# A change to a kernel

A Trainium2 kernel in raw Bass. Each change is traced through the code before it is run; then its result is given, and at the end why.

## The inputs

From the reference program:

~~~python
kernel_name = 'mk_flamingo_gated_d2_seqx_r4_0f6c3f'
~~~

The reference program's inputs, by name, type and shape:

~~~text
x: float32 [4, 1024, 256]
ctx_1024: float32 [4, 77, 256]
g_xattn: float32 [2]
g_ffn: float32 [2]
L0_xattn_wq: float32 [256, 256]
L0_xattn_bq: float32 [256]
L0_xattn_wk: float32 [256, 256]
L0_xattn_bk: float32 [256]
L0_xattn_wv: float32 [256, 256]
L0_xattn_bv: float32 [256]
L0_xattn_wo: float32 [256, 256]
L0_xattn_bo: float32 [256]
L0_ffn_w1_w: float32 [1024, 256]
L0_ffn_w1_s: float32 [1024]
L0_ffn_w2_w: float32 [1024, 256]
L0_ffn_w2_s: float32 [1024]
L0_ffn_h1_w: float32 [1024, 1024]
L0_ffn_h1_s: float32 [1024]
L0_ffn_h2_w: float32 [1024, 1024]
L0_ffn_h2_s: float32 [1024]
L0_ffn_w3_w: float32 [256, 1024]
L0_ffn_w3_s: float32 [256]
L1_xattn_ln_scale: float32 [256]
L1_xattn_ln_bias: float32 [256]
L1_xattn_Wq: float32 [256, 512]
L1_xattn_Wkv: float32 [256, 1024]
L1_xattn_Wo: float32 [512, 256]
L1_ffn_Wq: float32 [256, 512]
L1_ffn_Wkv: float32 [256, 1024]
L1_ffn_Ws: float32 [256, 8]
L1_ffn_Wo: float32 [8, 64, 256]
L1_ffn_bo: float32 [8, 256]
~~~

## The kernel

This version passes the check below. Parts that the changes do not touch are left out, as marked.

~~~python
from contextlib import ExitStack, contextmanager
import concourse.bass as bass
from concourse import mybir
F32 = mybir.dt.float32
F32R = mybir.dt.float32r
I32 = mybir.dt.int32
ALU = mybir.AluOpType
ACT = mybir.ActivationFunctionType
AX = mybir.AxisListType
P = 128
D = 256
DC = D // P
# ... lines 13 to 48 left out
def rsqrt_guess(own, eng, var, v_eps, half, y):
    own.step(eng.tensor_scalar(v_eps, var, EPS, None, ALU.add))
    own.link(eng.tensor_scalar(half, v_eps, -0.5, None, ALU.mult))
    own.step(eng.tensor_scalar(y.bitcast(I32), v_eps.bitcast(I32), 1, None, ALU.logical_shift_right))
def newton(own, eng, half, y, t):
    for _ in range(3):
        own.step(eng.tensor_tensor(t, y, y, ALU.mult))
        own.step(eng.tensor_tensor(t, t, half, ALU.mult))
        own.step(eng.tensor_scalar(t, t, 1.5, None, ALU.add))
        own.step(eng.tensor_tensor(y, y, t, ALU.mult))
def cross_attention(nc, ident, gate, x_src, x_dst, ctxT, wqT, wkT, wvT, woT, bias, ln2, H, tag):
    B, _, S = ctxT.shape
# ... lines 61 to 78 left out
    with semaphores(nc, tag) as sem, ExitStack() as ctx:
# ... lines 80 to 137 left out
        e_xt, e_q, e_s, e_t, e_pv, e_rt, e_o, e_k, e_v = (sem(n) for n in (
# ... lines 139 to 145 left out
        t_hi, t_lo = sem("t_hi"), sem("t_lo")
# ... lines 147 to 213 left out
        def _(pe):
# ... lines 215 to 256 left out
            def p_transpose(T, t, half):
                pe.wait_ge(a_exp, T + 1)
                for g in range(G // 2 * half, G // 2 * (half + 1)):
                    u = G * T + g
                    if not (isinstance(u, int) and u < 2):
                        pe.wait_ge(t_lo, u - 1)
# ... lines 263 to 266 left out
            def pv(n, par, part):
                if part == 0:
                    pe.wait_ge(t_lo, G * (2 * n + 1) + G // 2)
                elif part == 2:
                    pe.wait_ge(t_lo, G * (2 * n + 2))
                for h in range(H // 4 * part, H // 4 * (part + 1)):
                    c, j = divmod(h, HC)
                    for i, (v, a) in enumerate(split_passes(vpad, pt)):
                        mm = pe.matmul(ps_o[:, c, :], v[:, h * P:(h + 1) * P], a[:, par, h, :],
                                       start=j == 0 and i == 0, stop=j == HC - 1 and i == 2)
                if part == 3:
                    mm.then_inc(e_pv, 1)
# ... lines 279 to 307 left out
            def body(b, first):
                for p in range(PB):
# ... lines 310 to 329 left out
                    if one_before:
# ... lines 331 to 335 left out
                        pv(n - 1, (p - 1) % 2, 0)
# ... lines 337 to 340 left out
                    if one_before:
                        pv(n - 1, (p - 1) % 2, 1)
# ... lines 343 to 356 left out
                    if one_before:
                        pv(n - 1, (p - 1) % 2, 2)
                    p_transpose(T, 0, 1)
                    if one_before:
                        pe.wait_ge(qt_raw, n + 2)
                        r_transpose(n - 1)
                        pv(n - 1, (p - 1) % 2, 3)
# ... lines 364 to 370 left out
            pv(n - 1, (n - 1) % 2, 0)
            p_transpose(2 * n - 1, 1, 1)
            pv(n - 1, (n - 1) % 2, 1)
            pe.wait_ge(rt_copied, n - 1)
            out_proj(n - 2)
            pv(n - 1, (n - 1) % 2, 2)
            pe.wait_ge(d_fin, n - 1)
            r_transpose(n - 1)
            pv(n - 1, (n - 1) % 2, 3)
# ... lines 380 to 382 left out
        def _(act):
# ... lines 384 to 427 left out
            def v_parts(b, n):
                act.wait_ge(vt_raw, b + 1)
                if n is not None:
                    act.wait_ge(e_pv, n)
# ... lines 432 to 434 left out
            def prob_hi(T, par, t, half):
                for g in range(G // 2 * half, G // 2 * (half + 1)):
# ... lines 437 to 466 left out
            def body(b, first):
                for p in range(PB):
# ... lines 469 to 471 left out
                    if one_before:
                        if not first or p >= 3:
                            act.wait_ge(e_pv, n - 2)
# ... lines 475 to 483 left out
                    if two_before:
                        act.wait_ge(e_pv, n - 1)
# ... lines 486 to 615 left out
        def _(dve):
# ... lines 617 to 678 left out
            def prob_lo(T, par, t, half):
                for g in range(G // 2 * half, G // 2 * (half + 1)):
                    dve.wait_ge(t_hi, G * T + g + 1)
                    cols = slice(t * TOK, (t + 1) * TOK)
                    dve.tensor_tensor(pt[1][0:S, par, 4 * g:4 * g + 4, cols],
                                      ps_t[0:S, g % 2, :].rearrange("s (h q) -> s h q", h=4),
                                      pt[0][0:S, par, 4 * g:4 * g + 4, cols], ALU.subtract).then_inc(t_lo, 1)
# ... lines 686 to 693 left out
            def normalize(n):
                dve.wait_ge(e_pv, n + 1)
# ... lines 696 to 736 left out
            def body(b, first):
                for p in range(PB):
# ... lines 739 to 745 left out
                    if one_before:
                        if not first or p >= 3:
                            dve.wait_ge(e_pv, n - 2)
# ... lines 749 to 757 left out
                    if two_before:
                        residual(n - 2, (p - 2) % RING, b + p // 2)
                        dve.wait_ge(e_pv, n - 1)
# ... lines 761 to 804 left out
def feed_forward(nc, ident, gate, x_src, x_dst, fw, w, scales, s3, exact, tag):
# ... lines 806 to 815 left out
    with semaphores(nc, tag) as sem, ExitStack() as ctx:
# ... lines 817 to 870 left out
        def _(pe):
# ... lines 872 to 889 left out
            def body(b, u_, i_, first):
# ... lines 891 to 913 left out
                for half in range(2):
                    if half == 0 and not first:
                        pe.wait_ge(d_y, 2 * b)
                    for t in range(2 * half, 2 * half + 2):
# ... lines 918 to 996 left out
        def _(dve):
# ... lines 998 to 1017 left out
            def body(b, u_, i, first):
# ... lines 1019 to 1025 left out
                                             in1=silu[:, j % 2, :], op0=ALU.mult, op1=ALU.mult).then_inc(a_raw, 1)
                    if j:
                        a_low(b, j - 1)
                a_low(b, HC - 1)
                for u in range(U):
                    if exact:
                        dve.wait_ge(u_hi, U * b + u + 1)
                        dst = (hb if u < HC else ha)[1][:, u % HC, :]
                        hi = (hb if u < HC else ha)[0][:, u % HC, :]
                        dve.tensor_tensor(dst, raw[:, u % 2, :], hi, ALU.subtract).then_inc(u_lo, 1)
                    if u == HC // 2:
                        ln_stats(b + 1, 1 - u_, i + 1 if u_ == 0 else i + 2)
                for half in range(2):
                    t = slice(2 * half, 2 * half + 2)
                    dve.wait_ge(e_y, 2 * b + half + 1)
                    if not first:
                        dve.wait_ge(d_y, 2 * b + half - 1)
                    own.step(dve.tensor_tensor(y[:, half, :, :], ps_y[:, t, :], spread(s3[:, :].unsqueeze(1), 1, 2), ALU.mult))
                    dve.scalar_tensor_tensor(out=x[:, u_, t, :], in0=y[:, half, :, :], scalar=gate, in1=x[:, u_, t, :],
                                             op0=ALU.mult, op1=ALU.add).then_inc(d_y, 1)
            own.clear()
            blocks(dve, body, own)
def self_attention(nc, ident, gate, x_src, x_dst, wq_src, wk_src, wv_src, ws_src, wo_src, bo_src, B, H, topk):
    N = x_src.shape[0] // B
    NT = N // TOK
    KC = N // P
    HD = wq_src.shape[1]
    dh = HD // H
    CP = H // 2
    PT_ = NT // 2
    SLOTS = H * NT
    UNITS = SLOTS // 2
    PS = 2 * NT
    SCALE = float(dh) ** -0.5
    assert dh == 64 and N == 1024 and DC == 2
    xb_src = x_src.rearrange("(b t p) d -> b p t d", b=B, p=P)
    xb_dst = x_dst.rearrange("(b t p) d -> b p t d", b=B, p=P)
    xp_src = x_src.rearrange("(b q t p) d -> b q p t d", b=B, t=2, p=P)
    items = []
# ... lines 1065 to 1071 stand in the diff
    items += [(2, "h", 0), (3, "h", 1), (13, "x", 0), (14, "g", 0), (15, "x", 1), (PS + 4, "g", 1),
              (PS + 13, "x", 2), (PS + 14, "g", 2), (PS + 15, "x", 3), (2 * PS + 4, "g", 3)]
    items.sort(key=lambda i: i[0])
    items += [(SLOTS + i, "r", (CP - 1, i)) for i in range(2)] + [(SLOTS + 2 + i, "o", i) for i in range(PT_)]
    AT = {}
    for m, (slot, _, _) in enumerate(items):
        assert slot not in AT
        AT[slot] = m
    M = len(items)
    READS_ACT = ("k", "q", "v", "x", "g", "h")
    READS_DVE = ("k", "q", "v", "r", "o")
    ln_at = {1: 0, 8: 1, PS + 1: 2, PS + 8: 3}
    def count(kinds, m):
        return sum(kind in kinds for _, kind, _ in items[:m])
    ACT_M, DVE_M = count(READS_ACT, M), count(READS_DVE, M)
    R_M = 2 * CP
    with semaphores(nc, "E") as sem, ExitStack() as ctx:
        def sb(name, shape, dt=F32):
            return ctx.enter_context(nc.sbuf_tensor(f"E_{name}", shape, dt))
        xp = sb("xp", [P, 2, 2, D])
        stats = sb("stats", [P, 2, 6])
        mv = sb("mv", [P, 2, 2, 2])
        rs = sb("rs", [P, 2, 4, 2])
        xn = sb("xn", [P, 2, 2, D])
        xt = sb("xt", [P, DC, N])
        xb = xt[:, :, :].rearrange("p k n -> p (k n)").rearrange("p (t d) -> p t d", d=D)
        xt_part = [sb("xt_hi", [P, DC, N], F32R), sb("xt_lo", [P, DC, N], F32R)]
        w_raw = sb("w_raw", [P, 3, DC, P])
        wq = [sb("wq_hi", [P, DC, 2, P], F32R), sb("wq_lo", [P, DC, 2, P], F32R)]
        wk = [sb("wk_hi", [P, DC, P], F32R), sb("wk_lo", [P, DC, P], F32R)]
        wv = [sb("wv_hi", [P, DC, P], F32R), sb("wv_lo", [P, DC, P], F32R)]
        wo = [sb("wo_hi", [P, CP, D], F32R), sb("wo_lo", [P, CP, D], F32R)]
        ws = sb("ws", [P, DC, H])
        bo = sb("bo", [H, D])
        kk = sb("kk", [P, 2, 2, N], F32R)
        qq = [sb("q_hi", [P, 2, 2, N], F32R), sb("q_lo", [P, 2, 2, N], F32R)]
        vv = sb("vv", [P, 2, KC, 2, P], F32R)
        prob = sb("prob", [P, 2, N])
        pt = [sb("pt_hi", [P, 2, KC, PAIR], F32R), sb("pt_lo", [P, 2, KC, PAIR], F32R)]
# ... lines 1111 to 1118 left out
        o_part = [sb("o_hi", [P, CP, N], F32R), sb("o_lo", [P, CP, N], F32R)]
        logit = sb("logit", [P, NT, H])
        score = sb("score", [P, NT, H])
        before, equal = (wwide[:, :, :, :].rearrange("p n t w -> p (n t w)")[:, i * NT * H * H:(i + 1) * NT * H * H]
                         .rearrange("p (t i j) -> p t i j", i=H, j=H) for i in range(2))
        rank = sb("rank", [P, NT, H])
        one = sb("one", [P, 1])
        lower = sb("lower", [P, H, H])
        chosen = sb("chosen", [P, NT, H])
        chosenT = sb("chosenT", [H, NT, TOK])
        ps_s = ctx.enter_context(nc.psum_tensor("E_ps_s", [P, 2, N], F32))
        ps_t = ctx.enter_context(nc.psum_tensor("E_ps_t", [P, 2, 4, TOK], F32))
        ps_o = ctx.enter_context(nc.psum_tensor("E_ps_o", [P, 2, PAIR], F32))
        ps_m = ctx.enter_context(nc.psum_tensor("E_ps_m", [P, 512], F32))
        w_in, xb_in, xb_out, small = sem("w_in"), sem("xb_in"), sem("xb_out"), sem("small")
        wo_in, xb_free = sem("wo_in"), sem("xb_free")
        xp_in = [sem("xp_in0"), sem("xp_in1")]
        w_hi, w_lo, wo_hi, wo_lo = sem("s_w_hi"), sem("s_w_lo"), sem("s_wo_hi"), sem("s_wo_lo")
        stat, ln = sem("stat"), sem("ln")
        c_hi, c_lo = sem("convert_hi"), sem("convert_lo")
        e_s, e_t, e_pv, e_m = sem("pe_s"), sem("pe_t"), sem("pe_pv"), sem("pe_item")
        m_act, m_dve = sem("item_act"), sem("item_dve")
        d_max, a_exp, t_hi, t_lo = sem("max"), sem("exp"), sem("t_hi"), sem("t_lo")
        o_other, o_sum, d_wgt, p_wide = sem("o_other"), sem("o_sum"), sem("wgt"), sem("wide")
        o_hi, o_lo = sem("s_o_hi"), sem("s_o_lo")
        a_gate, d_chosen, e_chosenT, a_chosenT, s_lower = (sem(n) for n in (
            "a_gate", "chosen_done", "pe_chosenT", "a_chosenT", "lower_made"))
        batch_done = sem("batch_done")
        pre_pe, pre_act, pre_hi, pre_dve = sem("pre_pe"), sem("pre_act"), sem("pre_hi"), sem("pre_dve")
        own_v, own_a, own_p = sem("own_v"), sem("own_a"), sem("own_p")
        def batches(eng, body, own=None, waits=True):
            if own:
                own.clear()
            with eng.Fori(0, B) as b:
                if waits:
                    eng.wait_ge(batch_done, b + 1)
                body(b)
                if own:
                    own.clear()
# ... lines 1158 to 1164 stand in the diff
                       + [("v", (n,)) for n in range(2)])
        block = ctx.enter_context(nc.Block())
        @block.sync
        def _(sp):
            def load_w(c):
                for i, w in enumerate((wq_src, wk_src, wv_src)):
                    sp.dma_start(w_raw[:, i, :, :], w[:, c * P:(c + 1) * P].rearrange("(k p) n -> p k n", p=P)
                                 ).then_inc(w_in, 16)
            def load_xp(b, q):
                sp.dma_start(xp[:, q % 2, :, :], xp_src[b, q]).then_inc(xp_in[q % 2], 16)
            for q in range(2):
                load_xp(0, q)
            load_w(0)
            sp.dma_start(ws[:, :, :], ws_src.rearrange("(k p) n -> p k n", p=P)).then_inc(small, 16)
            sp.dma_start(bo[:, :], bo_src).then_inc(small, 16)
            for q in range(2, PT_):
                sp.wait_ge(ln, q - 1)
                load_xp(0, q)
            sp.dma_start(wo_raw, wo_src.rearrange("(c p) n -> p c n", p=P)).then_inc(wo_in, 16)
            def body(b, ahead):
                sp.wait_ge(batch_done, b + 1)
                for c in range(CP):
                    sp.wait_ge(w_lo, CP * b + c + 1)
                    load_w((c + 1) % CP)
                    if c < 2:
                        for q in (2 * c, 2 * c + 1):
                            sp.wait_ge(ln, PT_ * b + PT_ + q - 1)
                            load_xp(ahead, q)
                sp.wait_ge(c_lo, PT_ * b + 2 * PT_)
                sp.dma_start(xb, xb_src[b]).then_inc(xb_in, 16)
                for q in range(PT_):
                    sp.wait_ge(m_dve, DVE_M * b + DVE_M - PT_ + q + 1)
                    sp.dma_start(xb_dst[b][:, 2 * q:2 * q + 2, :], xb[:, 2 * q:2 * q + 2, :]).then_inc(xb_out, 16)
                sp.wait_ge(xb_out, 16 * PT_ * b + 16 * PT_)
                sp.sem_inc(xb_free, 1)
            sp.sem_inc(xb_free, 1)
            with sp.Fori(0, B - 1) as b:
                body(b, b + 1)
            body(B - 1, 0)
        @block.tensor
        def _(pe):
            def item(m, b):
                slot, kind, arg = items[m]
                if m:
                    prev = items[m - 1][1]
                    if prev in READS_DVE:
                        pe.wait_ge(m_dve, DVE_M * b + count(READS_DVE, m))
                    else:
                        pe.wait_ge(m_act, ACT_M * b + count(READS_ACT, m))
                run(kind, arg, b).then_inc(e_m, 1)
            def run(kind, arg, b):
                if kind in "kqv":
                    c = arg[0]
                    if arg[1:] in ((0,), (0, 0)) and kind == "k":
                        pe.wait_ge(w_hi, CP * b + c + 2)
                        pe.wait_ge(w_lo, CP * b + c + 2)
                        if c == CP - 1:
                            pe.wait_ge(c_hi, PT_ * b + 2 * PT_)
                            pe.wait_ge(c_lo, PT_ * b + 2 * PT_)
                    return {"k": k_proj, "q": q_proj, "v": v_proj}[kind](*arg[1:])
                if kind == "x":
                    return x_transpose(arg, PT_ * b + PT_ + arg + 1)
# ... lines 1227 to 1242 left out
                for t in range(2):
# ... lines 1244 to 1248 left out
                    for c in range(CP):
                        for a, w in split_passes(o_part, wo):
                            i += 1
                            mm = pe.matmul(out, a[:, c, cols], w[:, c, :], start=False, stop=i == 3 * CP)
# ... lines 1253 to 1257 left out
                        at = k * PAIR + t * TOK
                        mm = pe.transpose(ps_m[:, at:at + TOK], xn[:, q % 2, t, k * P:(k + 1) * P], ident[:, :])
                return mm
            def logits(q):
                for t in range(2):
                    for k in range(DC):
                        cols = slice((2 * q + t) * TOK, (2 * q + t + 1) * TOK)
                        mm = pe.matmul(ps_m[:, t * H:(t + 1) * H], xt[:, k, cols], ws[:, k, :],
                                       start=k == 0, stop=k == DC - 1)
                return mm
            def k_proj(n):
                for i, (k, (w, a)) in enumerate((k, x) for k in range(DC) for x in split_passes(wk, xt_part)):
                    mm = pe.matmul(ps_m[:, :], w[:, k, :], a[:, k, n * 512:(n + 1) * 512], start=i == 0,
                                   stop=i == 3 * DC - 1)
                return mm
            def q_proj(j, n):
                for i, (k, (w, a)) in enumerate((k, x) for k in range(DC) for x in split_passes(wq, xt_part)):
                    mm = pe.matmul(ps_m[:, :], w[:, k, j, :], a[:, k, n * 512:(n + 1) * 512], start=i == 0,
                                   stop=i == 3 * DC - 1)
                return mm
            def v_proj(n):
                for t in range(4):
                    cols = slice((4 * n + t) * TOK, (4 * n + t + 1) * TOK)
                    for i, (k, (a, w)) in enumerate((k, x) for k in range(DC) for x in split_passes(xt_part, wv)):
                        mm = pe.matmul(ps_m[:, t * P:(t + 1) * P], a[:, k, cols], w[:, k, :], start=i == 0,
                                       stop=i == 3 * DC - 1)
                return mm
            def scores(v):
                j, cp, cols = head(v) % 2, (head(v) // 2) % 2, slice((v % NT) * TOK, (v % NT + 1) * TOK)
                for n in range(2):
                    for i in range(2):
                        mm = pe.matmul(ps_s[:, v % 2, n * 512:(n + 1) * 512], qq[i][:, cp, j, cols],
                                       kk[:, cp, j, n * 512:(n + 1) * 512], start=i == 0, stop=i == 1)
                mm.then_inc(e_s, 1)
            def p_transpose(v, b):
                for g in range(2):
                    if v:
                        pe.wait_ge(t_lo, 2 * SLOTS * b + 2 * (v - 1) + g + 1)
                    for i in range(4):
# ... lines 1297 to 1312 stand in the diff
                x_transpose(q, q + 1).then_inc(pre_pe, 1)
                pe.wait_ge(pre_act, 2 * q + 1)
                if q == 0:
                    pe.wait_ge(small, 32)
                logits(q).then_inc(pre_pe, 1)
            pe.wait_ge(pre_act, 2 * PT_)
            pe.wait_ge(w_hi, 1)
            pe.wait_ge(w_lo, 1)
            pe.wait_ge(c_hi, PT_)
            pe.wait_ge(c_lo, PT_)
            for i, (f, arg) in enumerate(first_items):
                if i:
                    pe.wait_ge(pre_dve, i)
                {"k": k_proj, "q": q_proj, "v": v_proj}[f](*arg).then_inc(pre_pe, 1)
            def ready(v, b):
                if v % PS == 0 and v:
                    m = AT[v - PS + 10] + 1
                    pe.wait_ge(m_dve, DVE_M * b + count(READS_DVE, m))
            def body(b):
                scores(0)
                scores(1)
                for v in range(SLOTS):
                    pe.wait_ge(a_exp, SLOTS * b + v + 1)
                    if v + 2 < SLOTS:
# ... lines 1337 to 1351 stand in the diff
            pe.wait_ge(wo_hi, 1)
            pe.wait_ge(wo_lo, 1)
            batches(pe, body)
        def act_item(act, kind, arg, ready, done, par):
            ready()
            if kind == "k":
                cols = slice(arg[-1] * 512, arg[-1] * 512 + 512)
                act.activation(kk[0:64, par, 0, cols], ps_m[0:64, :], ACT.Copy)
                ins = act.activation(kk[64:P, par, 1, cols], ps_m[64:P, :], ACT.Copy)
            elif kind == "q":
                j, n = arg[-2:]
                ins = act.activation(qq[0][:, par, j, n * 512:(n + 1) * 512], ps_m[:, :], ACT.Copy, scale=SCALE)
            elif kind == "v":
                n = arg[-1]
                ins = act.activation(vv[:, par, 4 * n:4 * n + 4, :, 0:dh],
                                     ps_m[:, :].rearrange("p (t j w) -> p t j w", t=4, j=2), ACT.Copy)
            elif kind == "x":
                ins = act.activation(xt[:, :, arg * PAIR:(arg + 1) * PAIR],
                                     ps_m[:, :].rearrange("p (k q) -> p k q", k=DC), ACT.Copy)
            elif kind == "h":
                ins = act.activation(chosenT[:, 4 * arg:4 * arg + 4, :],
                                     ps_m[0:H, :].rearrange("h (t q) -> h t q", t=4), ACT.Copy)
            else:
                ins = act.activation(logit[:, 2 * arg:2 * arg + 2, :],
                                     ps_m[:, 0:2 * H].rearrange("p (t h) -> p t h", t=2), ACT.Copy)
            ins.then_inc(done, 1)
        def dve_item(dve, kind, arg, done, par):
            if kind == "k":
                cols = slice(arg[-1] * 512, arg[-1] * 512 + 512)
                dve.tensor_tensor(kk[64:P, par, 0, cols], ps_m[0:64, :], kk[0:64, par, 0, cols], ALU.subtract)
                ins = dve.tensor_tensor(kk[0:64, par, 1, cols], ps_m[64:P, :], kk[64:P, par, 1, cols], ALU.subtract)
            elif kind == "q":
                j, n = arg[-2:]
                cols = slice(n * 512, (n + 1) * 512)
                ins = dve.scalar_tensor_tensor(out=qq[1][:, par, j, cols], in0=ps_m[:, :], scalar=SCALE,
                                               in1=qq[0][:, par, j, cols], op0=ALU.mult, op1=ALU.subtract)
            else:
                n = arg[-1]
                ins = dve.tensor_tensor(vv[:, par, 4 * n:4 * n + 4, :, dh:P],
# ... lines 1391 to 1394 left out
        def _(act):
# ... lines 1396 to 1407 left out
            def exp(v, b):
                act.wait_ge(d_max, SLOTS * b + v + 1)
                if v >= 2:
                    act.wait_ge(e_t, 2 * SLOTS * b + 2 * (v - 1))
                act.activation(prob[:, v % 2, :], ps_s[:, v % 2, :], ACT.Exp, bias=negmax[:, v % 4:v % 4 + 1],
                               scale=1.0, accum_out=den[:, head(v), v % NT:v % NT + 1]).then_inc(a_exp, 1)
            def prob_hi(v, b):
                u = v // 2
                if u >= 2 and v % 2 == 0:
                    act.wait_ge(e_pv, UNITS * b + u - 1)
                for g in range(2):
                    act.wait_ge(e_t, 2 * SLOTS * b + 2 * v + g + 1)
                    act.activation(pt[0][:, u % 2, 4 * g:4 * g + 4, (v % 2) * TOK:(v % 2 + 1) * TOK],
                                   ps_t[:, g, :, :], ACT.Copy).then_inc(t_hi, 1)
            def other_half(u, b):
                act.wait_ge(e_pv, UNITS * b + u + 1)
                if u:
                    act.wait_ge(o_sum, UNITS * b + u)
                if (u // PT_) % 2 == 0:
                    ins = act.activation(ot_other[0:64, :], ps_o[64:P, u % 2, :], ACT.Copy)
                else:
                    ins = act.activation(ot_other[64:P, :], ps_o[0:64, u % 2, :], ACT.Copy)
                ins.then_inc(o_other, 1)
            def out_hi(c, n, b):
                act.wait_ge(m_dve, DVE_M * b + count(READS_DVE, r_item(c, n) + 1))
                act.activation(o_part[0][:, c, n * 512:(n + 1) * 512], ot[:, n, :], ACT.Copy).then_inc(o_hi, 1)
            def item(m, b):
                slot, kind, arg = items[m]
                if kind in READS_ACT:
                    c = arg[0] if kind in "kqv" else 0
                    if kind == "x" and arg == 0:
                        act.wait_ge(xb_free, b + 1)
                    act_item(act, kind, arg, lambda: act.wait_ge(e_m, M * b + m + 1), m_act, (c + 1) % 2)
                elif kind == "r":
                    out_hi(*arg, b)
            split_weights(1)
            for q in range(PT_):
                act_item(act, "x", q, lambda: act.wait_ge(pre_pe, 2 * q + 1), pre_act, 0)
                act.wait_ge(pre_act, 2 * q + 1)
                convert(q)
                act_item(act, "g", q, lambda: act.wait_ge(pre_pe, 2 * q + 2), pre_act, 0)
            for i, (kind, arg) in enumerate(first_items):
                act_item(act, kind, arg, lambda: act.wait_ge(pre_pe, 2 * PT_ + i + 1), pre_hi, 0)
            act.wait_ge(wo_in, 16)
            act.activation(wo[0][:, :, :], wo_raw, ACT.Copy).then_inc(wo_hi, 1)
            def body(b):
                act.activation(score[:, :, :], logit[:, :, :], ACT.Exp, scale=-1.0).then_inc(a_gate, 1)
# ... lines 1455 to 1464 stand in the diff
                        act.wait_ge(m_act, ACT_M * b + count(READS_ACT, AT[PS + 15] + 1))
                        for q in range(PT_):
                            convert(q)
# ... lines 1468 to 1474 stand in the diff
        @block.gpsimd
        def _(pool):
            own = Own(pool, own_p)
            def split_weights(n):
                pool.wait_ge(w_hi, n)
                for k in range(DC):
                    pool.tensor_tensor(wq[1][:, k, :, :].rearrange("p j (r w) -> p j r w", r=2),
                                       spread(w_raw[:, 0, k, :].rearrange("p (j w) -> p j w", j=2).unsqueeze(2), 2, 2),
                                       wq[0][:, k, :, :].rearrange("p j (r w) -> p j r w", r=2), ALU.subtract)
                pool.tensor_tensor(wk[1][:, :, :], w_raw[:, 1, :, :], wk[0][:, :, :], ALU.subtract)
                pool.tensor_tensor(wv[1][:, :, :], w_raw[:, 2, :, :], wv[0][:, :, :], ALU.subtract).then_inc(w_lo, 1)
            def layer_norm(q, n, wait_xn):
                pool.wait_ge(stat, n + 1)
                wait_xn()
                newton(own, pool, rs[:, q % 2, 1, :], rs[:, q % 2, 2, :], rs[:, q % 2, 3, :])
                for t in range(2):
                    ins = pool.tensor_scalar(xn[:, q % 2, t, :], xp[:, q % 2, t, :], mv[:, q % 2, t, 0:1],
                                             rs[:, q % 2, 2, t:t + 1], ALU.subtract, ALU.mult)
                ins.then_inc(ln, 1)
            def convert(q, n):
                pool.wait_ge(c_hi, n + 1)
                cols = slice(q * PAIR, (q + 1) * PAIR)
                pool.tensor_tensor(xt_part[1][:, :, cols], xt[:, :, cols], xt_part[0][:, :, cols],
                                   ALU.subtract).then_inc(c_lo, 1)
            def widen(c, n, b):
                pool.wait_ge(d_wgt, CP * b + c + 1)
                if c:
                    pool.wait_ge(e_m, M * b + r_item(c - 1, n) + 1)
                pool.tensor_tensor(wwide[:, n, :, :].rearrange("p t (j w) -> p t j w", j=2),
                                   spread(wgt[:, :, 4 * n:4 * n + 4].rearrange("p j t -> p t j").unsqueeze(3), 3, dh),
                                   one[:, :].unsqueeze(2).unsqueeze(3).broadcast_to([P, 4, 2, dh]),
                                   ALU.mult).then_inc(p_wide, 1)
            def out_lo(c, n, b):
                pool.wait_ge(o_hi, R_M * b + 2 * c + n + 1)
                cols = slice(n * 512, (n + 1) * 512)
                pool.tensor_tensor(o_part[1][:, c, cols], ot[:, n, :], o_part[0][:, c, cols],
                                   ALU.subtract).then_inc(o_lo, 1)
            own.link(pool.memset(one[:, :], 1.0))
            own.step(pool.memset(lower[:, :, :], 1.0))
            pool.affine_select(out=lower[:, :, :], in_=lower[:, :, :], compare_op=ALU.is_gt, fill=0.0,
                               base=0, pattern=[[1, H], [-1, H]], channel_multiplier=0).then_inc(s_lower, 1)
            layer_norm(0, 0, lambda: None)
            layer_norm(1, 1, lambda: None)
            split_weights(1)
            for q in range(PT_):
                convert(q, q)
                if q + 2 < PT_:
                    layer_norm(q + 2, q + 2, lambda: pool.wait_ge(pre_pe, 2 * q + 1))
            pool.wait_ge(wo_hi, 1)
            pool.tensor_tensor(wo[1][:, :, :], wo_raw, wo[0][:, :, :], ALU.subtract).then_inc(wo_lo, 1)
            def body(b):
                for v in range(SLOTS):
                    c, s = v // PS, v % PS
                    if s == 1:
                        split_weights(CP * b + c + 2)
                    if v in ln_at:
# ... lines 1531 to 1538 stand in the diff
                    if s == PS - 1:
                        widen(c, 0, b)
                        widen(c, 1, b)
                for n in range(2):
                    out_lo(CP - 1, n, b)
            batches(pool, body, own)
        @block.vector
        def _(dve):
            own = Own(dve, own_v)
            def ln_stats(q, n, times):
                dve.wait_ge(xp_in[q % 2], 16 * times)
                if not (isinstance(n, int) and n < 2):
                    dve.wait_ge(ln, n - 1)
                for t in range(2):
                    own.link(dve.bn_stats(stats[:, t, :], xp[:, q % 2, t, :]))
                own.wait()
                for t in range(2):
                    own.link(dve.bn_aggr(mv[:, q % 2, t, :], stats[:, t, :]))
                own.wait()
                rsqrt_guess(own, dve, mv[:, q % 2, :, 1], rs[:, q % 2, 0, :], rs[:, q % 2, 1, :], rs[:, q % 2, 2, :])
                dve.tensor_scalar(rs[:, q % 2, 2, :].bitcast(I32), rs[:, q % 2, 2, :].bitcast(I32), -1, RSQRT_MAGIC,
                                  ALU.mult, ALU.add).then_inc(stat, 1)
            def row_max(v, b):
                dve.wait_ge(e_s, SLOTS * b + v + 1)
                dve.tensor_reduce(negmax[:, v % 4:v % 4 + 1], ps_s[:, v % 2, :], AX.X, ALU.max,
                                  negate=True).then_inc(d_max, 1)
            def choose(b):
                dve.wait_ge(a_gate, b + 1)
                own.step(dve.tensor_scalar(score[:, :, :], score[:, :, :], 1.0, None, ALU.add))
                own.step(dve.reciprocal(score[:, :, :], score[:, :, :]))
                other = spread(score[:, :, :].unsqueeze(2), 2, H)
                mine = spread(score[:, :, :].unsqueeze(3), 3, H)
                own.link(dve.tensor_tensor(before, other, mine, ALU.is_gt))
                own.step(dve.tensor_tensor(equal, other, mine, ALU.is_equal))
                own.step(dve.tensor_tensor(equal, equal,
                                           spread(lower[:, :, :].unsqueeze(1), 1, NT), ALU.mult))
                own.step(dve.tensor_tensor(before, before, equal, ALU.add))
                own.step(dve.tensor_reduce(rank[:, :, :], before, AX.X, ALU.add))
                dve.scalar_tensor_tensor(out=chosen[:, :, :], in0=rank[:, :, :], scalar=float(topk),
                                         in1=score[:, :, :], op0=ALU.is_lt, op1=ALU.mult).then_inc(d_chosen, 1)
            def prob_lo(v, b):
                u = v // 2
                for g in range(2):
                    dve.wait_ge(t_hi, 2 * SLOTS * b + 2 * v + g + 1)
                    at = (slice(None), u % 2, slice(4 * g, 4 * g + 4), slice((v % 2) * TOK, (v % 2 + 1) * TOK))
                    dve.tensor_tensor(pt[1][at], ps_t[:, g, :, :], pt[0][at], ALU.subtract).then_inc(t_lo, 1)
            def out_sum(u, b):
                dve.wait_ge(o_other, UNITS * b + u + 1)
                rows = slice(0, 64) if (u // PT_) % 2 == 0 else slice(64, P)
                cols = slice((u % PT_) * PAIR, (u % PT_ + 1) * PAIR)
                dve.tensor_tensor(ot_raw[rows, cols], ps_o[rows, u % 2, :], ot_other[rows, :],
                                  ALU.add).then_inc(o_sum, 1)
            def weights_of(c, b):
                dve.wait_ge(a_exp, SLOTS * b + PS * (c + 1))
                if c:
                    dve.wait_ge(p_wide, R_M * b + 2 * c)
                else:
                    dve.wait_ge(d_chosen, b + 1)
                own.step(dve.reciprocal(wgt[:, :, :], den[:, 2 * c:2 * c + 2, :]))
                dve.tensor_tensor(wgt[:, :, :], wgt[:, :, :], chosen[:, :, 2 * c:2 * c + 2].rearrange("p t j -> p j t"),
                                  ALU.mult).then_inc(d_wgt, 1)
            def item(m, b):
                slot, kind, arg = items[m]
                if kind in "kqv":
                    dve.wait_ge(m_act, ACT_M * b + count(READS_ACT, m + 1))
                    dve_item(dve, kind, arg, m_dve, (arg[0] + 1) % 2)
                elif kind == "r":
                    c, n = arg
                    dve.wait_ge(e_m, M * b + m + 1)
                    dve.wait_ge(o_sum, UNITS * b + 2 * PT_ * (c + 1))
                    if c:
                        dve.wait_ge(o_lo, R_M * b + 2 * (c - 1) + n + 1)
                    dve.tensor_tensor(ot[:, n, :], ot_raw[:, n * 512:(n + 1) * 512], ps_m[:, :],
                                      ALU.mult).then_inc(m_dve, 1)
                elif kind == "o":
                    dve.wait_ge(e_m, M * b + m + 1)
                    if arg == 0:
                        dve.wait_ge(xb_in, 16 * b + 16)
                    rows = xb[:, 2 * arg:2 * arg + 2, :]
                    dve.scalar_tensor_tensor(out=rows, in0=ps_m[:, :].rearrange("p (t d) -> p t d", t=2),
                                             scalar=gate, in1=rows, op0=ALU.mult, op1=ALU.add).then_inc(m_dve, 1)
            for q in range(PT_):
                ln_stats(q, q, q // 2 + 1)
            for i, (kind, arg) in enumerate(first_items):
                dve.wait_ge(pre_hi, i + 1)
                dve_item(dve, kind, arg, pre_dve, 0)
            dve.wait_ge(s_lower, 1)
            dve.sem_inc(batch_done, 1)
            def body(b):
# ... lines 1628 to 1639 stand in the diff
                    if v in ln_at:
                        q = ln_at[v]
# ... lines 1642 to 1648 stand in the diff
                dve.sem_inc(batch_done, 1)
            batches(dve, body, own)
def ffn_weights(nc, fw, w, scales, s3, scale_src, s3_src, inexact, ident, tag):
    N = len(fw.src)
    RING = 4
    with semaphores(nc, tag) as sem, ExitStack() as ctx:
        stage = ctx.enter_context(nc.sbuf_tensor(f"{tag}_stage", [P, RING, WCH], F32))
        rest = ctx.enter_context(nc.sbuf_tensor(f"{tag}_rest", [P, 2, WCH], F32))
        worst = ctx.enter_context(nc.sbuf_tensor(f"{tag}_worst", [P, N + 1], F32))
        ps = ctx.enter_context(nc.psum_tensor(f"{tag}_ps", [P, 512], F32))
        loaded = [sem(f"loaded{i}") for i in range(RING)]
        small, rounded, diffed, worst_of, transposed = (sem(n) for n in (
            "small", "rounded", "diffed", "worst_of", "transposed"))
        block = ctx.enter_context(nc.Block())
        @block.sync
        def _(sp):
            for i, src in enumerate(fw.src):
                if i >= RING:
                    sp.wait_ge(diffed, i - RING + 1)
                sp.dma_start(stage[:, i % RING, :].rearrange("p (k n) -> p k n", n=src.shape[2]),
                             src).then_inc(loaded[i % RING], 16)
            for i, v in enumerate(scale_src):
                sp.dma_start(scales[:, i, :], v).then_inc(small, 16)
            sp.dma_start(s3[:, :], spread(s3_src.rearrange("(a n) -> a n", a=1), 0, P)).then_inc(small, 16)
            sp.wait_ge(small, 16 * (len(scale_src) + 1))
        @block.scalar
        def _(act):
            for i in range(N):
                act.wait_ge(loaded[i % RING], 16 * (i // RING + 1))
                act.activation(w[:, i * WCH:(i + 1) * WCH], stage[:, i % RING, :], ACT.Copy).then_inc(rounded, 1)
        @block.gpsimd
        def _(pool):
            for i in range(N):
                pool.wait_ge(rounded, i + 1)
                if i >= 2:
                    pool.wait_ge(worst_of, i - 1)
                pool.tensor_tensor(rest[:, i % 2, :], stage[:, i % RING, :], w[:, i * WCH:(i + 1) * WCH],
                                   ALU.subtract).then_inc(diffed, 1)
        @block.vector
# ... lines 1688 to 1727 left out
    with semaphores(nc, "S") as sem, nc.Block() as block:
# ... lines 1729 to 1746 left out
def gated_layers(nc, t, only=None):
# ... lines 1748 to 1773 left out
def laid_out(inputs):
# ... lines 1775 to 1778 left out
    for name, v in inputs.items():
# ... lines 1780 to 1786 left out
        elif name.endswith("Wkv"):
            half = v.shape[1] // 2
            a[name[:-3] + "Wk"], a[name[:-3] + "Wv"] = v[:, :half], v[:, half:]
# ... lines 1790 to 1794 left out
    return {name: np.ascontiguousarray(v) for name, v in a.items()}
def kernel(**inputs):
# ... lines 1797 to 1800 left out
    tensors = {n: nc.dram_tensor(f"in_{n}", list(v.shape), mybir.dt.from_np(v.dtype), kind="ExternalInput").ap()
               for n, v in arrays.items()}
    tensors["out"] = nc.dram_tensor("out_x", list(arrays["x"].shape), F32, kind="ExternalOutput").ap()
    gated_layers(nc, tensors)
    r = run_bass_kernel_spmd(nc, [{f"in_{n}": v for n, v in arrays.items()}], core_ids=[0])
    return r.results[0]["out_x"].reshape(inputs["x"].shape)
~~~

## The check

Each version is built for the chip and then run in the instruction-level simulator with its race detector on. The run must end, and the outputs must be finite and agree with the reference within bounds. A version can fail by a data race, a semaphore race, a deadlock, NaN or inf, wrong values, a read of memory that it has not written, or a refusal by the build. The simulator fills memory that was never written with NaN and refuses most reads of bytes that still belong to an earlier tile. The race detector takes semaphore waits and drains, with what follows from them, as order. Queue order serves between TensorE's matmuls and transposes, except in the row-tile case below; on another engine it does not order a compute instruction's write after an earlier compute instruction's read, whatever the distance. It also counts as data races, when nothing orders them, two engines on one PSUM bank and 32-partition quadrant, reads included; two matmuls from different row tiles of one tiling mode into one bank and quadrant; and two Pool instructions in which different Q7 cores both read or both write the same 16 partitions, the cores being counted from each operand's start partition. A wait on an engine's compute instruction covers its earlier compute instructions. Most reads of SBUF or PSUM bytes last written under another tensor's name are refused, padding included.

## Change 1, to the kernel above

~~~diff
--- before.py
+++ after.py
@@ -1065,7 +1065,7 @@
     for c in range(CP):
         s = PS * c
         if c:
-            items += [(s + 1, "r", (c - 1, 0)), (s + 2, "r", (c - 1, 1))]
+            items += [(s + 2, "r", (c - 1, 0)), (s + 3, "r", (c - 1, 1))]
         items += [(s + 5, "k", (c, 0)), (s + 6, "k", (c, 1))]
         items += [(s + 7 + i, "q", (c, i // 2, i % 2)) for i in range(4)]
         items += [(s + 11, "v", (c, 0)), (s + 12, "v", (c, 1))]
@@ -1158,7 +1158,7 @@
         def head(v):
             return v // NT
         def r_item(c, n):
-            return AT[(PS * (c + 1) + 1 if c < CP - 1 else SLOTS) + n]
+            return AT[(PS * (c + 1) + 2 if c < CP - 1 else SLOTS) + n]
         def at_x(q):
             return [m for m, (_, kind, arg) in enumerate(items) if kind == "x" and arg == q][0]
         first_items = ([("k", (n,)) for n in range(2)] + [("q", (j, n)) for j in range(2) for n in range(2)]
@@ -1297,16 +1297,17 @@
                         at = (4 * g + i) * P
                         mm = pe.transpose(ps_t[:, g, i, :], prob[:, v % 2, at:at + P], ident[:, :])
                     mm.then_inc(e_t, 1)
-            def pv(u, b):
+            def pv(u, half, b):
                 h = u // PT_
-                pe.wait_ge(t_lo, 2 * SLOTS * b + 4 * (u + 1))
-                if u >= 2:
+                pe.wait_ge(t_lo, 2 * SLOTS * b + 4 * u + 3 + half)
+                if u >= 2 and half == 0:
                     pe.wait_ge(o_sum, UNITS * b + u - 1)
-                for i in range(KC):
+                for i in range(KC // 2 * half, KC // 2 * (half + 1)):
                     for n, a in enumerate(pt):
                         mm = pe.matmul(ps_o[:, u % 2, :], vv[:, (h // 2) % 2, i, h % 2, :], a[:, u % 2, i, :],
                                        start=i == 0 and n == 0, stop=i == KC - 1 and n == 1)
-                mm.then_inc(e_pv, 1)
+                if half:
+                    mm.then_inc(e_pv, 1)
             for q in range(PT_):
                 if q:
                     pe.wait_ge(pre_act, 2 * q)
@@ -1337,15 +1338,16 @@
                         ready(v + 2, b)
                         scores(v + 2)
                     p_transpose(v, b)
-                    if v % 2 == 0 and v:
+                    if v >= 2:
                         u = v // 2 - 1
-                        if u % (2 * PT_) == 0 and u:
+                        if u % (2 * PT_) == 0 and u and v % 2 == 0:
                             m = AT[2 * u - PS + 12] + 1
                             pe.wait_ge(m_dve, DVE_M * b + count(READS_DVE, m))
-                        pv(u, b)
+                        pv(u, v % 2, b)
                     if v in AT:
                         item(AT[v], b)
-                pv(UNITS - 1, b)
+                for half in range(2):
+                    pv(UNITS - 1, half, b)
                 for m in range(AT[SLOTS], M):
                     item(m, b)
             pe.wait_ge(pre_dve, len(first_items))
@@ -1455,10 +1457,10 @@
                 exp(0, b)
                 exp(1, b)
                 for v in range(SLOTS):
-                    if v % 2 and v >= 3:
-                        other_half((v - 3) // 2, b)
                     if v - 1 in AT:
                         item(AT[v - 1], b)
+                    if v % 2 == 0 and v >= 4:
+                        other_half((v - 4) // 2, b)
                     if v % PS == 1:
                         split_weights(CP * b + v // PS + 2)
                     if v == (CP - 1) * PS:
@@ -1468,7 +1470,8 @@
                     prob_hi(v, b)
                     if v + 2 < SLOTS:
                         exp(v + 2, b)
-                other_half(UNITS - 1, b)
+                for u in (UNITS - 2, UNITS - 1):
+                    other_half(u, b)
                 for m in range(AT[SLOTS], M):
                     item(m, b)
             batches(act, body, own)
@@ -1531,8 +1534,8 @@
                         q = ln_at[v]
                         layer_norm(q, PT_ * b + PT_ + q,
                                    lambda: pool.wait_ge(e_m, M * b + at_x(q - 2) + 1) if q >= 2 else None)
-                    if c and s in (3, 4):
-                        out_lo(c - 1, s - 3, b)
+                    if c and s in (4, 5):
+                        out_lo(c - 1, s - 4, b)
                     if v == (CP - 1) * PS + 4:
                         for q in range(PT_):
                             convert(q, PT_ * b + PT_ + q)
@@ -1628,12 +1631,12 @@
                 row_max(0, b)
                 row_max(1, b)
                 for v in range(SLOTS):
+                    if v - 1 in AT:
+                        item(AT[v - 1], b)
                     if v + 2 < SLOTS:
                         row_max(v + 2, b)
-                    if v % 2 and v >= 3:
-                        out_sum((v - 3) // 2, b)
-                    if v - 1 in AT:
-                        item(AT[v - 1], b)
+                    if v % 2 == 0 and v >= 4:
+                        out_sum((v - 4) // 2, b)
                     prob_lo(v, b)
                     if v == 0:
                         choose(b)
@@ -1642,7 +1645,8 @@
                         ln_stats(q, PT_ * b + PT_ + q, (b + 1) * (PT_ // 2) + q // 2 + 1)
                     if v % PS == PS - 1:
                         weights_of(v // PS, b)
-                out_sum(UNITS - 1, b)
+                for u in (UNITS - 2, UNITS - 1):
+                    out_sum(u, b)
                 for m in range(AT[SLOTS], M):
                     item(m, b)
                 dve.wait_ge(m_dve, DVE_M * b + DVE_M)
~~~

### Trace

1. Hunks in order.
   - Items: the `"r"` items move from slots `s + 1, s + 2` to `s + 2, s + 3` (`ps_m`, `e_m`, `m_dve`).
   - `r_item`: offset `+ 1` becomes `+ 2`.
   - PE `pv(u, half, b)`: eight key blocks become two halves. The `t_lo` target becomes `4 * u + 3 + half`, the `o_sum` wait stays on half 0, and `e_pv` is incremented on half 1 (`ps_o`, `pt`, `vv`).
   - PE body: unit u runs at v = 2u+2 (half 0) and v = 2u+3 (half 1), with a tail of two halves.
   - ACT body: `item` comes first, and `other_half` moves from odd v = 2u+3 to even v = 2u+4 (`ps_o`, `ot_other`, `o_other`). The tail takes two units.
   - Pool: `out_lo` at s = 4, 5.
   - DVE body: `item` comes first, and `out_sum` moves from v = 2u+3 to v = 2u+4 (`ps_o`, `ot_raw`, `o_sum`). The tail takes two units.

2. Numbers: N = 1024. `xt[:, :, arg * PAIR:...]` with `PT_` quarters makes PAIR 256, so TOK = 128, NT = 8, KC = 8, PT_ = 4 and PS = 16.

3. Do the item slots collide? For c = 1, r sits at 18, 19, k at 21, 22, q at 23 to 26, v at 27, 28. The fixed slots are 2, 3, 13, 14, 15, 20, 29, 30, 31, 36. For c = 2, r sits at 34, 35. No slot repeats, so `assert slot not in AT` holds. `r_item(0, 0)` looks up 16 + 2 = 18, which exists.

4. Does half 0 read finished probabilities? `prob_lo(v)` increments `t_lo` once for each g. Unit u covers v = 2u and 2u+1. Count 4u+3 is g = 0 of v = 2u+1, so blocks 0 to 3 are complete for both columns, and half 0 uses i = 0..3. Half 1 waits for 4u+4, when blocks 4 to 7 are complete. `pt[0]` is covered too, since `prob_lo` waited on `t_hi`. This read is ordered.

5. Do the accumulation flags survive the split? `start` is at i = 0, n = 0 and `stop` at i = 7, n = 1. Between the halves PE issues an item into `ps_m`, scores into `ps_s` and transposes into `ps_t`; the next unit's `start` comes only after half 1. The PSUM tensors are `ps_s` 2·1024·4 = 8 KiB, `ps_t` 2·4·128·4 = 4 KiB, `ps_o` 2·256·4 = 2 KiB and `ps_m` 2 KiB. That totals 16 KiB, all eight banks. Hence `ps_o` is exactly one bank, and both of its u % 2 halves lie in it. The groups never interleave, so no start clears an open group's bits.

6. That single bank raises a question: is each PE write into it ordered against the ACT and DVE reads of the other half? The Trainium skill's PSUM page says that two engines on one bank and quadrant collide even at disjoint columns, and the check counts this as a race.
   Readers of unit u-1: `act.activation(ot_other[0:64, :], ps_o[64:P, u % 2, :], ACT.Copy)`, then `dve.tensor_tensor(ot_raw[rows, cols], ps_o[rows, u % 2, :], ...)`.
   The next writer is pv(u), whose explicit wait is `pe.wait_ge(o_sum, UNITS * b + u - 1)`. That covers out_sum(0..u-2) only, not out_sum(u-1).

7. In the before version, `t_lo` supplied the missing order. `out_sum((v - 3) // 2, b)` at v = 2u+1 is out_sum(u-1) and stood before `prob_lo(2u+1)`. pv(u) waited for `t_lo` 4(u+1), the last increment of that `prob_lo`. Therefore out_sum(u-1), and through `o_other` also other_half(u-1), came before pv(u).

8. After the change, out_sum(u-1) runs at v = 2u+2, after `prob_lo(2u+1)`. First case, u = 1, b = 0:
   - PE at v = 3 ends pv(0, 1) with `e_pv` = 1. At v = 4 it waits for `a_exp` 5, issues scores(6), and p_transpose(4) waits for `t_lo` 7 and 8. pv(1, 0) then waits for `t_lo` 7, with no `o_sum` wait since u < 2, and writes `ps_o[:, 1, :]`.
   - DVE: `prob_lo(3)` brings `t_lo` to 8. At v = 4 come the item of slot 3 if DVE reads it, row_max(6), out_sum(0), then prob_lo(4).
   - ACT: after prob_hi(3) and exp(5), v = 4 runs the item of slot 3, then other_half(0), which waits for `e_pv` 1 and reads `ps_o[64:P, 0, :]`.
   Once `t_lo` = 8, PE can issue pv(1, 0) while other_half(0) and out_sum(0) are still to run.

9. Does another wait close it? exp(4), behind `a_exp` 5, is issued by ACT in its v = 2 trip, before other_half(0). `ready` acts only where v % PS == 0, so not for scores(6). PE's slot 3 item ("h", 1) waits for `m_act` of the slot 2 item, which ACT runs in its v = 3 trip, also before other_half(0). In the other direction, ACT's wait on `e_pv` 1 says nothing of the later pv(1, 0). So PE writes all four quadrants of the bank with nothing ordering it against ACT's read of partitions 64 to 127 or DVE's read of 0 to 63.

10. Middle trip, u = 5: pv(5, 0) at v = 12 waits for `o_sum` 4 and `t_lo` 23, while out_sum(4) comes at DVE v = 12 after `t_lo` 24. The gap is the same. Half 1 at v = 13 is safe, since p_transpose(13) waits for prob_lo(12), which follows out_sum(4). Tail: pv(UNITS-1, 0) needs `t_lo` into prob_lo(SLOTS-1) and `o_sum` only through out_sum(UNITS-3), and out_sum(UNITS-2) stands after that `prob_lo`, so it is open too.

11. Can it deadlock? ACT at v = 4 needs `e_pv` 1 from PE v = 3, which needs `t_lo` through prob_lo(2), behind ACT's v = 2 trip. prob_hi(4) needs `e_pv` 1, the same count. The r item of slot 18 is consumed by DVE at v = 19 and needs `o_sum` 8; out_sum(7) ran at v = 18. No cycle appears.

12. Is `ot_raw` overwritten early? out_sum(8) at v = 20 writes columns 0 to 255, which the r item (0, 0) read at v = 19. ACT at v = 20 runs `out_hi(0, 1)` first, waiting on `m_dve` of the second r item; other_half(8) then raises `o_other`, for which out_sum(8) waits. Ordered. Pool `out_lo` at s = 4, 5 waits on `o_hi`, raised in ACT trips 19 and 20; that closes.

13. Values would be right in a run without collisions, since the columns are disjoint and the flags intact. The only fault found is the unordered shared bank of `ps_o`, met at the first pv(1, 0) of batch 0 and repeated for every later unit. The forecast is a data race of the PSUM bank kind, between PE's pv(u, 0) and the reads in other_half(u-1) and out_sum(u-1).

Verdict before the run: it fails with a data race (chance of passing: 4 in 100).

### Result

The version failed with a data race.

~~~text
PsumBankConflict: PSUM bank conflict (core 0): PE WRITE(E_ps_o) and the earlier Activation READ(E_ps_o) both use PSUM bank 6, partitions 64-95, and nothing orders them: the earlier instruction is Activation instruction #1101 and engine PE is only synchronized with Activation instructions through #1098.
Prior Instruction I-15949 : ACT Activation wait:S[E_pe_pv]>=R[Activation_tmp_15946] out=[dt.float32@E_ot_other_set:[[256, 64], [1, 256]]] in=[dt.float32@E_ps_o_set+32768:[[512, 64], [1, 256]], 0, 1, 0] func=ActivationFunctionType.Copy  update:S[E_o_other]++1
Current Instruction I-13187 :  PE Matmult wait:S[E_t_lo]>=R[PE_tmp_13172] out=[dt.float32@E_ps_o_set+256:[[512, 128], [1, 256]]] in=[dt.float32r@E_pt_hi_set+2048:[[4096, 128], [1, 256]], dt.float32r@E_vv_set:[[4096, 128], [1, 128]]] start_tensor_calc=True stop_tensor_calc=False tile_size=(128, 128) tile_position=(0, 0) 
~~~

## Trying a fix

Steps 6 to 10 found this: bank 6 is `ps_o`, the PE write at element 256 with start true is `pv(1, 0)`, and Activation #1101 is `other_half(0)` reading partitions 64 to 127. PE must wait for `out_sum(u - 1)` before every half 0, tail included.

~~~diff
--- before.py
+++ after.py
@@ -1301,6 +1301,6 @@
                 h = u // PT_
                 pe.wait_ge(t_lo, 2 * SLOTS * b + 4 * u + 3 + half)
-                if u >= 2 and half == 0:
-                    pe.wait_ge(o_sum, UNITS * b + u - 1)
+                if u and half == 0:
+                    pe.wait_ge(o_sum, UNITS * b + u)
                 for i in range(KC // 2 * half, KC // 2 * (half + 1)):
                     for n, a in enumerate(pt):
~~~

Count UNITS*b + u covers `out_sum(u - 1)` and, through `o_other`, `other_half(u - 1)`. The risk is deadlock: that `out_sum` needs `e_pv` from trip 2u+1 and `e_s` from scores(2u+4), both issued by PE before `pv(u, 0)`; the tail closes likewise. The next `o_sum` increment follows `pv(u, 1)`, so the count is unambiguous. A second fault in left-out lines remains possible, though the printed orders recounted clean. Chance of passing: 88 in 100.

The patched version passed the check.

The pass confirms that the new count orders both readers of `ps_o` before `pv(u, 0)`, without deadlock; the patched version was not run on a chip. It cures the fault. It gives up the overlap of half 0 with the previous unit's readers, and keeps the split. "Before every half 0" is too wide: `if u and half == 0` skips u = 0. That the failing pair was units 1 and 0 is likely, not printed.

## Why change 1 failed

Rule, from the Trainium skill's PSUM page and the check's text: accesses by two engines to one bank and 32-partition quadrant must be ordered, reads and disjoint columns included. Before the change, `out_sum(u - 1)` stood in the DVE queue before the `prob_lo` whose last `t_lo` count `pv(u)` waited for, and this ordered the DVE read and, through `o_other`, the ACT read before the write; the explicit `o_sum` count stopped one unit short.

A chip would be harmed where the accesses overlap: the page reports `PSUM_COLLISION` and wrong data in colliding reads.

The trace in hindsight. The forecast of the trace was right. Steps 6 to 9 decided it: one bank for both halves of `ps_o`, `t_lo` as the old protection, and pv(1, 0) with no wait on out_sum(0).

Step 2 inferred PAIR and TOK, whose definitions are in left-out lines; the 256 columns and the `+2048` in the result agree with PAIR = 256 and KC = 8. Step 5's account of the items rests partly on left-out lines.

The result confirms the shared bank and the missing order against ACT. The DVE out_sum pair and the tail of step 10 are not named by it; the same new wait covers both in the patched version. Step 11's no-deadlock finding was not shown by the failing run. The patched version, which waits for more, did run to its end.

To carry over. When the readers of a PSUM bank move to a later loop trip, check whether a writer's wait on some other semaphore had been covering them through queue position. Count that wait again for every unit sharing the bank, the first ones included.
